# Reordering of the attention pipeline in phase one: value projection moved to the head of the next trip, probability transposes and pre-stage steps re-interleaved on PE, ACT and DVE

A Trainium2 kernel in raw Bass, reviewed for correctness before it was run.

## The reference

~~~python
import numpy as np
import jax
import jax.numpy as jnp
def _softmax(x, axis=-1):
    return jax.nn.softmax(x, axis=axis)
def _gelu(x):
    return jax.nn.gelu(x, approximate=True)
def _silu(x):
    return jax.nn.silu(x)
def _sigmoid(x):
    return jax.nn.sigmoid(x)
def _layernorm(x, axis=-1, eps=1e-05):
    m = jnp.mean(x, axis=axis, keepdims=True)
    v = jnp.var(x, axis=axis, keepdims=True)
    return (x - m) / jnp.sqrt(v + eps)
def _scatter_add(tgt, idx, src, axis=0):
    return tgt.at[idx].add(src)
def _segment_sum(src, seg, n):
    return jax.ops.segment_sum(src, seg, n)
kernel_name = 'mk_early_fusion_d1_tok_img768_r4_2a2ab4'
def setup_inputs(seed: int=0):
    np.random.seed(seed)
    _w = jnp.asarray
    def _rec_inputs():
        import jax
        import jax.numpy as jnp
        _rk = jax.random.key(seed)
        x = -0.00016672 + 0.999947 * jax.random.normal(jax.random.fold_in(_rk, 1), (32, 3, 96, 96), jnp.float32)
        txt = -0.0020558 + 1.41328 * jax.random.normal(jax.random.fold_in(_rk, 2), (32, 128, 192), jnp.float32)
        return (x, txt)
    x, txt = _rec_inputs()
    def _L0_tok_setup():
        import jax, jax.numpy as jnp
        import numpy as np
        B, C, H, W = (64, 3, 96, 96)
        P = 16
        NH, NW = (H // P, W // P)
        N = NH * NW
        PATCH_DIM = C * P * P
        DIM = 192
        def _layernorm(x, g, b, eps=1e-05):
            mu = jnp.mean(x, axis=-1, keepdims=True)
            var = jnp.var(x, axis=-1, keepdims=True)
            return (x - mu) * jax.lax.rsqrt(var + eps) * g + b
        key = jax.random.key(seed)
        ks = jax.random.split(key, 8)
        img = jax.random.normal(ks[0], (B, C, H, W), dtype=jnp.float32)
        ln1_g = jnp.ones((PATCH_DIM,), jnp.float32)
        ln1_b = jnp.zeros((PATCH_DIM,), jnp.float32)
        W_lin = jax.random.normal(ks[1], (PATCH_DIM, DIM), jnp.float32) / np.sqrt(PATCH_DIM)
        b_lin = jnp.zeros((DIM,), jnp.float32)
        ln2_g = jnp.ones((DIM,), jnp.float32)
        ln2_b = jnp.zeros((DIM,), jnp.float32)
        pos_embedding = jax.random.normal(ks[2], (1, N + 1, DIM), jnp.float32)
        cls_token = jax.random.normal(ks[3], (1, 1, DIM), jnp.float32)
        return {'img': img, 'ln1_g': ln1_g, 'ln1_b': ln1_b, 'W_lin': W_lin, 'b_lin': b_lin, 'ln2_g': ln2_g, 'ln2_b': ln2_b, 'pos_embedding': pos_embedding, 'cls_token': cls_token}
    _L0_tok_all = _L0_tok_setup()
    _L0_tok_in = {k: v for k, v in _L0_tok_all.items() if k in ('ln1_g', 'ln1_b', 'W_lin', 'b_lin', 'ln2_g', 'ln2_b', 'pos_embedding', 'cls_token')}
    del _L0_tok_all
    def _L0_attn_setup():
        import jax, jax.numpy as jnp
        import numpy as np
        import math
        B, S, D = (4, 1024, 192)
        key = jax.random.key(seed)
        ks = jax.random.split(key, 7)
        sc = 0.02
        return {'x': jax.random.normal(ks[0], (B, S, D), dtype=jnp.float32), 'Wq': jax.random.normal(ks[1], (D, D), dtype=jnp.float32) * sc, 'bq': jax.random.normal(ks[2], (D,), dtype=jnp.float32) * sc, 'Wk': jax.random.normal(ks[3], (D, D), dtype=jnp.float32) * sc, 'bk': jax.random.normal(ks[4], (D,), dtype=jnp.float32) * sc, 'Wv': jax.random.normal(ks[5], (D, D), dtype=jnp.float32) * sc, 'bv': jax.random.normal(ks[6], (D,), dtype=jnp.float32) * sc}
    _L0_attn_all = _L0_attn_setup()
    _L0_attn_in = {k: v for k, v in _L0_attn_all.items() if k in ('Wq', 'bq', 'Wk', 'bk', 'Wv', 'bv')}
    del _L0_attn_all
    def _L0_ffn_setup():
        import jax, jax.numpy as jnp
        import numpy as np
        E = 192
        H = 12
        D = E // H
        HID = 768
        NEXP = 4
        TOPK = 2
        EPS = 1e-05
        def _ln(x, g, b):
            m = jnp.mean(x, axis=-1, keepdims=True)
            v = jnp.mean(jnp.square(x - m), axis=-1, keepdims=True)
            return (x - m) * jax.lax.rsqrt(v + EPS) * g + b
        key = jax.random.key(seed)
        ks = jax.random.split(key, 10)
        s = 0.02
        return {'x': jax.random.normal(ks[0], (8, 256, E), jnp.float32), 'ln1_g': jnp.ones((E,), jnp.float32), 'ln1_b': jnp.zeros((E,), jnp.float32), 'in_w': jax.random.normal(ks[1], (3 * E, E), jnp.float32) * s, 'in_b': jnp.zeros((3 * E,), jnp.float32), 'out_w': jax.random.normal(ks[2], (E, E), jnp.float32) * s, 'out_b': jnp.zeros((E,), jnp.float32), 'mlp_w1': jax.random.normal(ks[3], (E, HID), jnp.float32) * s, 'mlp_b1': jnp.zeros((HID,), jnp.float32), 'mlp_w2': jax.random.normal(ks[4], (HID, E), jnp.float32) * s, 'mlp_b2': jnp.zeros((E,), jnp.float32), 'ln2_g': jnp.ones((E,), jnp.float32), 'ln2_b': jnp.zeros((E,), jnp.float32), 'gate_w': jax.random.normal(ks[5], (NEXP, E), jnp.float32) * s, 'gate_b': jnp.zeros((NEXP,), jnp.float32), 'exp_w1': jax.random.normal(ks[6], (NEXP, E, HID), jnp.float32) * s, 'exp_b1': jnp.zeros((NEXP, HID), jnp.float32), 'exp_w2': jax.random.normal(ks[7], (NEXP, HID, E), jnp.float32) * s, 'exp_b2': jnp.zeros((NEXP, E), jnp.float32)}
    _L0_ffn_all = _L0_ffn_setup()
    _L0_ffn_in = {k: v for k, v in _L0_ffn_all.items() if k in ('ln1_g', 'ln1_b', 'in_w', 'in_b', 'out_w', 'out_b', 'mlp_w1', 'mlp_b1', 'mlp_w2', 'mlp_b2', 'ln2_g', 'ln2_b', 'gate_w', 'gate_b', 'exp_w1', 'exp_b1', 'exp_w2', 'exp_b2')}
    del _L0_ffn_all
    return {'x': x, 'txt': txt, 'L0_tok_ln1_g': _L0_tok_in['ln1_g'], 'L0_tok_ln1_b': _L0_tok_in['ln1_b'], 'L0_tok_W_lin': _L0_tok_in['W_lin'], 'L0_tok_b_lin': _L0_tok_in['b_lin'], 'L0_tok_ln2_g': _L0_tok_in['ln2_g'], 'L0_tok_ln2_b': _L0_tok_in['ln2_b'], 'L0_tok_pos_embedding': _L0_tok_in['pos_embedding'], 'L0_tok_cls_token': _L0_tok_in['cls_token'], 'L0_attn_Wq': _L0_attn_in['Wq'], 'L0_attn_bq': _L0_attn_in['bq'], 'L0_attn_Wk': _L0_attn_in['Wk'], 'L0_attn_bk': _L0_attn_in['bk'], 'L0_attn_Wv': _L0_attn_in['Wv'], 'L0_attn_bv': _L0_attn_in['bv'], 'L0_ffn_ln1_g': _L0_ffn_in['ln1_g'], 'L0_ffn_ln1_b': _L0_ffn_in['ln1_b'], 'L0_ffn_in_w': _L0_ffn_in['in_w'], 'L0_ffn_in_b': _L0_ffn_in['in_b'], 'L0_ffn_out_w': _L0_ffn_in['out_w'], 'L0_ffn_out_b': _L0_ffn_in['out_b'], 'L0_ffn_mlp_w1': _L0_ffn_in['mlp_w1'], 'L0_ffn_mlp_b1': _L0_ffn_in['mlp_b1'], 'L0_ffn_mlp_w2': _L0_ffn_in['mlp_w2'], 'L0_ffn_mlp_b2': _L0_ffn_in['mlp_b2'], 'L0_ffn_ln2_g': _L0_ffn_in['ln2_g'], 'L0_ffn_ln2_b': _L0_ffn_in['ln2_b'], 'L0_ffn_gate_w': _L0_ffn_in['gate_w'], 'L0_ffn_gate_b': _L0_ffn_in['gate_b'], 'L0_ffn_exp_w1': _L0_ffn_in['exp_w1'], 'L0_ffn_exp_b1': _L0_ffn_in['exp_b1'], 'L0_ffn_exp_w2': _L0_ffn_in['exp_w2'], 'L0_ffn_exp_b2': _L0_ffn_in['exp_b2']}
def reference(x, txt, L0_tok_ln1_g, L0_tok_ln1_b, L0_tok_W_lin, L0_tok_b_lin, L0_tok_ln2_g, L0_tok_ln2_b, L0_tok_pos_embedding, L0_tok_cls_token, L0_attn_Wq, L0_attn_bq, L0_attn_Wk, L0_attn_bk, L0_attn_Wv, L0_attn_bv, L0_ffn_ln1_g, L0_ffn_ln1_b, L0_ffn_in_w, L0_ffn_in_b, L0_ffn_out_w, L0_ffn_out_b, L0_ffn_mlp_w1, L0_ffn_mlp_b1, L0_ffn_mlp_w2, L0_ffn_mlp_b2, L0_ffn_ln2_g, L0_ffn_ln2_b, L0_ffn_gate_w, L0_ffn_gate_b, L0_ffn_exp_w1, L0_ffn_exp_b1, L0_ffn_exp_w2, L0_ffn_exp_b2):
    import jax
    import jax.numpy as jnp
    def _L0_tok_ref(img, ln1_g, ln1_b, W_lin, b_lin, ln2_g, ln2_b, pos_embedding, cls_token):
        import jax, jax.numpy as jnp
        import numpy as np
        B, C, H, W = (64, 3, 96, 96)
        P = 16
        NH, NW = (H // P, W // P)
        N = NH * NW
        PATCH_DIM = C * P * P
        DIM = 192
        def _layernorm(x, g, b, eps=1e-05):
            mu = jnp.mean(x, axis=-1, keepdims=True)
            var = jnp.var(x, axis=-1, keepdims=True)
            return (x - mu) * jax.lax.rsqrt(var + eps) * g + b
        b = img.shape[0]
        x = img.reshape(b, C, NH, P, NW, P)
        x = jnp.transpose(x, (0, 2, 4, 3, 5, 1))
        x = x.reshape(b, N, PATCH_DIM)
        x = _layernorm(x, ln1_g, ln1_b)
        x = jnp.einsum('bnp,pd->bnd', x, W_lin) + b_lin
        x = _layernorm(x, ln2_g, ln2_b)
        cls = jnp.broadcast_to(cls_token, (b, 1, DIM))
        x = jnp.concatenate([cls, x], axis=1)
        x = x + pos_embedding[:, :N + 1]
        return x
    def _L0_attn_ref(x, Wq, bq, Wk, bk, Wv, bv):
        import jax, jax.numpy as jnp
        import numpy as np
        import math
        B, S, D = (4, 1024, 192)
        q = jnp.einsum('bsd,ed->bse', x, Wq) + bq
        k = jnp.einsum('bsd,ed->bse', x, Wk) + bk
        v = jnp.einsum('bsd,ed->bse', x, Wv) + bv
        scale = 1.0 / math.sqrt(x.shape[-1])
        scores = jnp.einsum('bsd,btd->bst', q, k) * scale
        return jnp.einsum('bst,btd->bsd', scores, v)
    def _L0_ffn_ref(x, ln1_g, ln1_b, in_w, in_b, out_w, out_b, mlp_w1, mlp_b1, mlp_w2, mlp_b2, ln2_g, ln2_b, gate_w, gate_b, exp_w1, exp_b1, exp_w2, exp_b2):
        import jax, jax.numpy as jnp
        import numpy as np
        E = 192
        H = 12
        D = E // H
        HID = 768
        NEXP = 4
        TOPK = 2
        EPS = 1e-05
        def _ln(x, g, b):
            m = jnp.mean(x, axis=-1, keepdims=True)
            v = jnp.mean(jnp.square(x - m), axis=-1, keepdims=True)
            return (x - m) * jax.lax.rsqrt(v + EPS) * g + b
        B, N, _ = x.shape
        h = _ln(x, ln1_g, ln1_b)
        qkv = h @ in_w.T + in_b
        q, k, v = jnp.split(qkv, 3, axis=-1)
        q = q.reshape(B, N, H, D)
        k = k.reshape(B, N, H, D)
        v = v.reshape(B, N, H, D)
        scores = jnp.einsum('bqhd,bkhd->bhqk', q, k) / jnp.sqrt(jnp.float32(D))
        attn = jax.nn.softmax(scores, axis=-1)
        ctx = jnp.einsum('bhqk,bkhd->bqhd', attn, v).reshape(B, N, E)
        x = x + ctx @ out_w.T + out_b
        x = x + jax.nn.gelu(x @ mlp_w1 + mlp_b1, approximate=False) @ mlp_w2 + mlp_b2
        xm = _ln(x, ln2_g, ln2_b)
        logits = xm @ gate_w.T + gate_b
        topv, topi = jax.lax.top_k(logits, TOPK)
        gates = jax.nn.softmax(topv, axis=-1)
        onehot = jax.nn.one_hot(topi, NEXP, dtype=x.dtype)
        comb = jnp.einsum('bnk,bnke->bne', gates, onehot)
        moe_out = jnp.zeros_like(x)
        for e in range(NEXP):
            he = jax.nn.gelu(xm @ exp_w1[e] + exp_b1[e], approximate=False)
            oe = he @ exp_w2[e] + exp_b2[e]
            moe_out = moe_out + comb[..., e:e + 1] * oe
        return x + moe_out
    h = _L0_tok_ref(x, L0_tok_ln1_g, L0_tok_ln1_b, L0_tok_W_lin, L0_tok_b_lin, L0_tok_ln2_g, L0_tok_ln2_b, L0_tok_pos_embedding, L0_tok_cls_token)
    h = jnp.concatenate([h, txt], axis=1)
    h = h + _L0_attn_ref(_layernorm(h, axis=-1), L0_attn_Wq, L0_attn_bq, L0_attn_Wk, L0_attn_bk, L0_attn_Wv, L0_attn_bv)
    h = h + _L0_ffn_ref(_layernorm(h, axis=-1), L0_ffn_ln1_g, L0_ffn_ln1_b, L0_ffn_in_w, L0_ffn_in_b, L0_ffn_out_w, L0_ffn_out_b, L0_ffn_mlp_w1, L0_ffn_mlp_b1, L0_ffn_mlp_w2, L0_ffn_mlp_b2, L0_ffn_ln2_g, L0_ffn_ln2_b, L0_ffn_gate_w, L0_ffn_gate_b, L0_ffn_exp_w1, L0_ffn_exp_b1, L0_ffn_exp_w2, L0_ffn_exp_b2)
    return h
_drawn_inputs = setup_inputs
def setup_inputs(seed=0):
    import zlib
    import numpy as np
    out = dict(_drawn_inputs(seed))
    spreads = {'L0_tok_ln1_g': (1.0, 0.2),
     'L0_tok_ln1_b': (0.0, 0.269),
     'L0_tok_b_lin': (0.0, 0.1),
     'L0_tok_ln2_g': (1.0, 0.2),
     'L0_tok_ln2_b': (0.0, 0.1),
     'L0_ffn_ln1_g': (1.0, 0.6),
     'L0_ffn_ln1_b': (0.0, 0.8),
     'L0_ffn_in_b': (0.0, 0.682),
     'L0_ffn_out_b': (0.0, 0.445),
     'L0_ffn_mlp_b1': (0.0, 0.549),
     'L0_ffn_mlp_b2': (0.0, 0.398),
     'L0_ffn_ln2_g': (1.0, 0.6),
     'L0_ffn_ln2_b': (0.0, 0.8),
     'L0_ffn_gate_b': (0.0, 0.412),
     'L0_ffn_exp_b1': (0.0, 0.8),
     'L0_ffn_exp_b2': (0.0, 0.289)}
    factors = {'L0_attn_bq': 2.724,
     'L0_attn_bk': 2.902,
     'L0_attn_bv': 2.884,
     'L0_ffn_in_w': 8.0,
     'L0_ffn_out_w': 4.411,
     'L0_ffn_exp_w1': 2.723}
    for name, (base, spread) in spreads.items():
        noise = np.random.default_rng([zlib.crc32(name.encode()), seed]).standard_normal(out[name].shape)
        drawn = base * np.exp(spread * noise) if base else spread * noise
        out[name] = jnp.asarray(drawn.astype(out[name].dtype))
    for name, factor in factors.items():
        out[name] = (out[name] * factor).astype(out[name].dtype)
    return out
~~~

## The kernel before

This version passed the check below.

Parts that the change does not touch are left out, as marked.

~~~python
from contextlib import ExitStack
import numpy as np
import concourse.bass as bass
from concourse import mybir
F32 = mybir.dt.float32
F32R = mybir.dt.float32r
ALU = mybir.AluOpType
ACT = mybir.ActivationFunctionType
AX_X = mybir.AxisListType.X
P = 128
B = 32
NPATCH = 36
NIMG = NPATCH + 1
NTXT = 128
S = NIMG + NTXT
D = 192
DA = D + 1
PD = 768
HID = 768
NH = 12
HD = D // NH
NE = 4
NF = NE + 1
PAIRS = B // 2
KP = PD // P
KH = HID // P
KD = (128, 64)
KA = (128, 65)
EPS = 1e-5
TB = 120
TG = 4
GT = TB * TG
GROUPS = B * S // GT
assert GROUPS * GT == B * S
PXW = NTXT + 64 + S
HEAD_SCALE = float(HD) ** -0.5
# ... lines 37 to 48 left out
def build_program(nc, a, out):
    ctx = ExitStack()
    def sem(name):
        return ctx.enter_context(nc.semaphore(name))
    def sb(stack, name, shape, dt=F32):
        return stack.enter_context(nc.sbuf_tensor(name, shape, dt))
    h1d = nc.dram_tensor("h1_scratch", [B, S, D], F32, kind="Internal").ap()
    x1d = nc.dram_tensor("x1_scratch", [B, S, D], F32, kind="Internal").ap()
    PS = ctx.enter_context(nc.psum_tensor("PS", [P, 8, 512], F32))
# ... lines 58 to 71 left out
    AT = sb(one, "AT", [P, 2, DA])
# ... lines 73 to 83 left out
    XP = sb(one, "XP", [P, PD])
    XN = sb(one, "XN", [P, PD])
    XNT = sb(one, "XNT", [P, KP, P])
    Y = sb(one, "Y", [P, D])
    Y2 = sb(one, "Y2", [P, D])
    H = sb(one, "H", [P, 3, D])
    XA = sb(one, "XA", [P, 3, DA])
    XAT = sb(one, "XAT", [P, 2, 2, D])
    GS = sb(one, "GS", [P, 2, 2, DA])
    T1 = sb(one, "T1", [P, 2, 2, D])
    PM = sb(one, "PM", [P, 2, 2, D])
    H1 = sb(one, "H1", [P, 3, D])
    U = sb(one, "U", [P, 3, D])
    UB = sb(one, "UB", [P, 3, D])
    Z = sb(one, "Z", [P, 3, D])
    ZT = sb(one, "ZT", [P, 2, 2, D])
    QK = sb(one, "QK", [P, 6, 2, D])
    VX = sb(one, "VX", [P, 2, 2, NH, 32])
    PX = sb(one, "PX", [P, 2, 3, PXW])
    PT = sb(one, "PT", [P, 6, 3, 2 * D])
    CT = sb(one, "CT", [P, 3, 3 * P])
    rec = sb(one, "rec", [P, 3, NH])
    CN = sb(one, "CN", [P, 3, D])
    CNT = sb(one, "CNT", [P, 2, 3 * P])
# ... lines 108 to 134 left out
    X = sb(two, "X", [TB, TG, D])
    HH = sb(two, "HH", [TB, TG, D])
    ACC = sb(two, "ACC", [TB, TG, D])
    X2 = sb(two, "X2", [TB, TG, D])
    Z2 = sb(two, "Z2", [TB, TG, D])
    XH = sb(two, "XH", [P, GT], F32R)
    XL = sb(two, "XL", [P, GT], F32R)
    XS = sb(two, "XS", [P, GT], F32R)
    GF = sb(two, "GF", [P, 3, GT])
    GH = sb(two, "GH", [P, 2, KH, GT], F32R)
    GL = sb(two, "GL", [P, 2, KH, GT], F32R)
# ... lines 146 to 189 left out
    qk_ps = sem("qk_ps")
    qk_ready = sem("qk_ready")
    v_ps = sem("v_ps")
    v_ready = sem("v_ready")
    score_ps = sem("score_ps")
    max_ready = sem("max_ready")
    prob_ready = sem("prob_ready")
    probT_ps = sem("probT_ps")
    probT_dve_ready = sem("probT_dve_ready")
    probT_act_ready = sem("probT_act_ready")
    ctxT_ps = sem("ctxT_ps")
    ctxT_ready = sem("ctxT_ready")
# ... lines 202 to 232 left out
    out_stored = sem("out_stored")
    def probT_views(g):
        u, c = g // 3, g % 3
        t, half = u // 2, u % 2
# ... lines 237 to 242 left out
    NCONST = 49
    NVEC = 14
# ... lines 245 to 387 left out
            if x1_before is not None:
                pool.wait_ge(x1_ready, x1_before)
            for t in range(3):
                last = nc.gpsimd.tensor_tensor(UB[:, t, :], U[:, t, :], ob[:, :], ALU.add)
            last.then_inc(ub_ready, 1)
        pre(0, None)
        with pool.Fori(0, PAIRS - 1) as i:
            pre(i + 1, i + 1)
        pool.wait_ge(x1_ready, PAIRS)
        nc.gpsimd.memset(onesf[:, :], 1.0).then_inc(phase_done, 1)
        nc.gpsimd.memset(tri[:, :, :], 1.0).then_inc(pool_step, 1)
        pool.wait_ge(pool_step, 5)
        nc.gpsimd.affine_select(out=tri[:, :, :], in_=tri[:, :, :], compare_op=ALU.is_gt, fill=0.0, base=0,
                                pattern=[[1, NE], [-1, NE]], channel_multiplier=0).then_inc(pool_step, 1)
        pool.wait_ge(pool_step, 6)
        with pool.Fori(0, GROUPS) as n:
            pool.wait_ge(var2_ready, n + 1)
            nc.gpsimd.tensor_tensor(rs2[:, :], ve2[:, :], eps_half[0:TB, 0:TG], ALU.pow).then_inc(rstd2_ready, 1)
            pool.wait_ge(out_stored, n * 16 + 1)
            nc.gpsimd.tensor_tensor(ACC[:, :, :], X2[:, :, :], HH[:, :, :], ALU.add).then_inc(acc_init, 1)
    @block.scalar
    def _(act):
        def copy(dst, src, scale=1.0):
            return nc.scalar.activation(dst, src, ACT.Copy, scale=scale)
        act.wait_ge(setup_ps, 1)
        copy(AT[:, 0, :], PS[:, 0, 0:DA], float(D) ** -0.5)
        copy(AT[0:65, 1, :], PS[0:65, 0, DA:2 * DA], float(D) ** -0.5).then_inc(setup_act, 1)
        act.wait_ge(setup_ps, 4)
        copy(vbT[:, 0, :], PS[:, 5, 0:P])
        copy(vbT[0:64, 1, :], PS[0:64, 5, P:2 * P]).then_inc(setup_act, 1)
        def transposed(dst, bank, rows, ready):
            copy(dst[:, 0, :, :], PS[:, bank, 0:2 * D].rearrange("p (b c) -> p b c", b=2))
            copy(dst[0:rows, 1, :, :], PS[0:rows, bank + 1, 0:2 * D].rearrange("p (b c) -> p b c", b=2)).then_inc(ready, 1)
        def exps(i, u):
            act.wait_ge(max_ready, i * 6 + u + 1)
            if u >= 2:
                act.wait_ge(probT_ps, i * 18 + 3 * (u - 2) + 3)
            for c in range(3):
                for r in range(2):
                    to = r * (NTXT + 64)
                    last = nc.scalar.activation(PX[:, u % 2, c, to:to + S], PS[:, 2 * (u % 2) + r, c * S:(c + 1) * S], ACT.Exp,
                                                bias=nb[:, u, 3 * r + c:3 * r + c + 1], scale=HEAD_SCALE)
            last.then_inc(prob_ready, 1)
        def probsT(i, u):
            for g in range(3 * u, 3 * u + 3):
                if g % 2:
                    act.wait_ge(probT_ps, i * 18 + g + 1)
                    copy(*probT_views(g)).then_inc(probT_act_ready, 1)
        def xnT(j):
            act.wait_ge(xnT_ps, j + 1)
            copy(XNT[:, 0:4, :], PS[:, 6, :].rearrange("p (k c) -> p k c", k=4))
            copy(XNT[:, 4:6, :], PS[:, 7, 0:2 * P].rearrange("p (k c) -> p k c", k=2)).then_inc(xnT_ready, 1)
        def xaT(j):
            act.wait_ge(xaT_ps, j + 1)
            transposed(XAT, 6, 65, xaT_ready)
        def lin_mat(j, step):
            dst, w = ((GS, DA), (T1, D), (PM, D))[step]
            for b in range(2):
                act.wait_ge(lin_mat_ps, j * 6 + 2 * step + b + 1)
                copy(dst[:, b, 0, 0:w], PS[:, 6 + b, 0:w])
                copy(dst[0:65, b, 1, 0:w], PS[0:65, 6 + b, w:2 * w]).then_inc(lin_mat_ready, 1)
        def zT(j):
            act.wait_ge(zT_ps, j + 1)
            transposed(ZT, 6, 64, zT_ready)
        def qk(j):
            for m in range(6):
                act.wait_ge(qk_ps, j * 6 + m + 1)
                nc.scalar.activation(QK[:, m, :, :], PS[:, 6 + m % 2, 0:2 * D].rearrange("p (b c) -> p b c", b=2),
                                     ACT.Identity, bias=qkb[:, m:m + 1], scale=1.0).then_inc(qk_ready, 1)
        def contextsT(i):
            for b in range(2):
                act.wait_ge(ctxT_ps, i * 3 + b + 1)
                src = PS[:, b, 0:2 * D].rearrange("p (c q) -> p c q", c=2)
                copy(CT[:, 0:2, P * b:P * b + P], src[:, :, 0:P])
                copy(CT[:, 0:2, 2 * P + 64 * b:2 * P + 64 * b + 64], src[:, :, P:D]).then_inc(ctxT_ready, 1)
            act.wait_ge(ctxT_ps, i * 3 + 3)
            src = PS[:, 2, 0:2 * D].rearrange("p (b q) -> p b q", b=2)
            copy(CT[:, 2, 0:2 * P].rearrange("p (b q) -> p b q", b=2), src[:, :, 0:P])
            copy(CT[:, 2, 2 * P:3 * P].rearrange("p (b q) -> p b q", b=2), src[:, :, P:D]).then_inc(ctxT_ready, 1)
        def normedT(i):
            act.wait_ge(cnT_ps, i + 1)
            copy(CNT[:, 0, :], PS[:, 0, 0:3 * P])
            copy(CNT[0:64, 1, :], PS[0:64, 1, 0:3 * P]).then_inc(cnT_ready, 1)
        def body(i, j):
            core, pre = i is not None, j is not None
            core and exps(i, 0)
            pre and xnT(j)
            core and exps(i, 1)
            core and probsT(i, 0)
            core and exps(i, 2)
            core and probsT(i, 1)
            pre and xaT(j)
            core and exps(i, 3)
            pre and lin_mat(j, 0)
            core and probsT(i, 2)
            core and exps(i, 4)
            pre and lin_mat(j, 1)
            core and probsT(i, 3)
            core and exps(i, 5)
            pre and lin_mat(j, 2)
            core and probsT(i, 4)
            core and probsT(i, 5)
            core and contextsT(i)
            pre and zT(j)
            core and normedT(i)
            pre and qk(j)
        body(None, 0)
        with act.Fori(0, PAIRS - 1) as i:
            body(i, i + 1)
        body(PAIRS - 1, None)
        act.wait_ge(x1_ready, PAIRS)
        nc.scalar.activation(ones33[:, :], ident[0:33, 0:TB], ACT.Copy, scale=0.0, bias=1.0).then_inc(phase_done, 1)
        act.wait_ge(vec_in, NVEC * 16)
        act.wait_ge(phase_done, 4)
        for f in range(NF):
            act.wait_ge(raw_in[f % 2], (f // 2 + 1) * 64)
            for k in range(2):
                nc.scalar.activation(w1r[:, f, 2 * k, :], rw1[:, f % 2, k, :], ACT.Copy, scale=(g2c[:, k:k + 1] if f else 1.0))
            copy(w2r[:, f, :, 0:D], rw2[:, f % 2, :, :]).then_inc(hi_ready, 1)
        def split_high(i, q):
            act.wait_ge(actT_ps, i * 2 + q + 1)
            copy(XH[:, :], PS[:, 0, 0:GT])
            copy(XS[0:64, :], PS[0:64, 1, 0:GT]).then_inc(actT_hi, 1)
        def gelus(n, slot):
            for m in range(KH):
                q = slot * KH + m
                act.wait_ge(up_ps, n * (NF * KH) + q + 1)
                act.wait_ge(hid_ready, n * (NF * KH) + q + 1)
                nc.scalar.activation(GF[:, q % 3, :], PS[:, 2 + q % 2, 0:GT], ACT.Gelu,
                                     bias=b1c[:, slot, m:m + 1], scale=1.0).then_inc(gelu_ready, 1)
        with act.Fori(0, GROUPS) as n:
            split_high(n, 0)
            gelus(n, 0)
            split_high(n, 1)
            act.wait_ge(ldiff_ready, n + 1)
            nc.scalar.activation(lex[:, :, :], ldf[:, :, :], ACT.Exp).then_inc(lexp_ready, 1)
            for slot in range(1, NF):
                gelus(n, slot)
    @block.vector
    def _(dve):
        steps = Steps(dve_step, dve)
        tt, ts, cp = nc.vector.tensor_tensor, nc.vector.tensor_scalar, nc.vector.tensor_copy
        stt = nc.vector.scalar_tensor_tensor
        dve.wait_ge(const_in, NCONST * 16)
        cp(lnp_rep[:, :, :], lnp_b[:, :].unsqueeze(2).to_broadcast([P, KP, P]))
        cp(fb_rep[:, 0, :], fb[:, 0:1].to_broadcast([P, P]))
        cp(fb_rep[0:64, 1, :], fb[0:64, 1:2].to_broadcast([64, P])).then_inc(setup_dve, 1)
        tt(b2m[:, :], b2m[:, :], clsb[:, :], ALU.add)
        dve.wait_ge(setup_ps, 3)
# ... lines 537 to 567 left out
            stats(j, 1, lambda c: XP[:, c * PD // 2:(c + 1) * PD // 2], 1, True)
        def patch_normed(j):
            normed(j, 1, lambda t: XP[:, :], lambda t: XN[:, :], 1).then_inc(xn_ready, 1)
        def token_stats(j):
            dve.wait_ge(tok_ps, j + 1)
            steps.link(tt(Y[:, :], PS[:, 6, 0:D], lin_bias[:, :], ALU.add))
            stats(j, 2, lambda t: Y[:, :], 1)
        def tokens(j):
            dve.wait_ge(rstd_ready, j * 5 + 2)
            steps.link(stt(Y2[:, :], Y[:, :], mv[:, 1, 0, 0:1], g2m[:, :], ALU.subtract, ALU.mult))
            steps.link(stt(H[:, 2, :], Y2[:, :], rs[:, 1, 0:1], b2m[:, :], ALU.mult, ALU.add))
            dve.wait_ge(txt_in, j * 16 + 16)
            stats(j, 3, lambda t: H[:, t, :], 3)
        def lin_in(j):
            normed(j, 3, lambda t: H[:, t, :], lambda t: XA[:, t, 0:D], 3).then_inc(xa_ready, 1)
        def lin_out(j):
            dve.wait_ge(lin_ps, j + 1)
            dve.wait_ge(h1_stored, j * 48 + 1)
            tt(H1[:, 0:2, :], PS[:, 6, 0:2 * D].rearrange("p (t d) -> p t d", t=2), H[:, 0:2, :], ALU.add)
            tt(H1[:, 2, :], PS[:, 7, 0:D], H[:, 2, :], ALU.add).then_inc(h1_ready, 1)
            dve.wait_ge(h1_ready, j + 1)
            stats(j, 4, lambda t: H1[:, t, :], 3)
        def u_stats(j, ub_before):
            if ub_before is not None:
                dve.wait_ge(ub_ready, ub_before)
            normed(j, 4, lambda t: H1[:, t, :], lambda t: U[:, t, :], 3).then_inc(u_ready, 1)
            dve.wait_ge(u_ready, j + 1)
            stats(j, 5, lambda t: U[:, t, :], 3)
        def z_out(j):
            normed(j, 5, lambda t: U[:, t, :], lambda t: Z[:, t, :], 3).then_inc(z_ready, 1)
        def values(j):
            dve.wait_ge(v_ps, j + 1)
            cp(VX[:, 0, :, :, 0:HD], PS[:, 6, 0:2 * D].rearrange("p (b h e) -> p b h e", b=2, h=NH))
            for r in range(2):
                dst = VX[64 * r:64 * r + NIMG, 1, :, :, 0:HD].rearrange("p b (g r) e -> p (b g) r e", r=2)[:, :, r, :]
                src = PS[0:NIMG, 7, 0:2 * D].rearrange("p (g r e) -> p g r e", r=2, e=HD)[:, :, r, :]
                last = cp(dst, src)
            last.then_inc(v_ready, 1)
        def maxima(i, u):
            dve.wait_ge(score_ps, i * 6 + u + 1)
            src = PS[:, 2 * (u % 2):2 * (u % 2) + 2, 0:3 * S].rearrange("p a (s k) -> p a s k", s=3)
            steps.link(nc.vector.tensor_reduce(mx[:, u, :].rearrange("p (a s) -> p a s", a=2), src, AX_X, ALU.max))
            ts(nb[:, u, :], mx[:, u, :], -HEAD_SCALE, None, ALU.mult).then_inc(max_ready, 1)
        def probsT(i, u):
            for g in range(3 * u, 3 * u + 3):
                if g % 2 == 0:
                    dve.wait_ge(probT_ps, i * 18 + g + 1)
                    cp(*probT_views(g)).then_inc(probT_dve_ready, 1)
        def contexts(i):
            for t in range(3):
                dve.wait_ge(ctx_ps, i * 3 + t + 1)
                src = PS[:, 3 + t, 0:NH * 32].rearrange("p (h e) -> p h e", h=NH)
                steps.link(nc.vector.reciprocal(rec[:, t, :], src[:, :, HD]))
                tt(CN[:, t, :].rearrange("p (h e) -> p h e", h=NH), src[:, :, 0:HD],
                   rec[:, t, :].unsqueeze(2).to_broadcast([P, NH, HD]), ALU.mult).then_inc(ctx_ready, 1)
        def x1_out(i):
            dve.wait_ge(proj_ps, i + 1)
            dve.wait_ge(ub_ready, i + 1)
            dve.wait_ge(x1_stored, i * 48 + 1)
            tt(X1[:, 0:2, :], PS[:, 2, 0:2 * D].rearrange("p (t d) -> p t d", t=2), UB[:, 0:2, :], ALU.add)
            tt(X1[:, 2, :], PS[:, 3, 0:D], UB[:, 2, :], ALU.add).then_inc(x1_ready, 1)
        def body(i, j):
            core, pre = i is not None, j is not None
            pre and patch_stats(j)
            core and maxima(i, 0)
            pre and patch_normed(j)
            core and maxima(i, 1)
            core and probsT(i, 0)
            core and maxima(i, 2)
            pre and token_stats(j)
            core and probsT(i, 1)
            pre and tokens(j)
            core and maxima(i, 3)
            pre and lin_in(j)
            core and probsT(i, 2)
            core and maxima(i, 4)
            core and probsT(i, 3)
            core and maxima(i, 5)
            core and probsT(i, 4)
            pre and lin_out(j)
            core and probsT(i, 5)
            pre and u_stats(j, j if core else None)
            pre and z_out(j)
            core and contexts(i)
            core and x1_out(i)
            pre and values(j)
        body(None, 0)
        before = steps.base + steps.k
        N_STEPS = 22
        with dve.Fori(0, PAIRS - 1) as i:
            steps.at(before + i * N_STEPS)
            body(i, i + 1)
            assert steps.k == N_STEPS, steps.k
        steps.at(before + (PAIRS - 1) * N_STEPS)
        body(PAIRS - 1, None)
        steps.at(steps.base + steps.k)
        dve.wait_ge(x1_stored, PAIRS * 48 + 1)
        dve.wait_ge(h1_stored, PAIRS * 48 + 1)
        steps.link(nc.vector.memset(b2r[:, :, :].bitcast(F32), 0.0))
        cp(comb[:, 0, 0:1], ident[0:TB, 0:1]).then_inc(phase_done, 2)
        dve.wait_ge(phase_done, 4)
        dve.wait_ge(vec_in, NVEC * 16)
        steps.link(cp(b2r[0:1, :, :], rb2[:, :, :]))
        tt(b2r[32:33, :, :], rb2[:, :, :], b2r[0:1, :, :].bitcast(F32), ALU.subtract)
        cp(b2rep[:, :, :], b2c[:, :].unsqueeze(2).to_broadcast([P, 2, P])).then_inc(bias_ready, 1)
        for k in range(2):
            steps.link(ts(gwr[:, 2 * k, :], gwf[:, k, :], g2c[:, k:k + 1], None, ALU.mult))
            stt(gwr[:, 2 * k + 1, :], gwf[:, k, :], g2c[:, k:k + 1], gwr[:, 2 * k, :].bitcast(F32), ALU.mult, ALU.subtract)
        for f in range(NF):
            dve.wait_ge(hi_ready, f + 1)
            for k in range(2):
                hi = w1r[:, f, 2 * k, :].bitcast(F32)
                if f:
                    stt(w1r[:, f, 2 * k + 1, :], rw1[:, f % 2, k, :], g2c[:, k:k + 1], hi, ALU.mult, ALU.subtract)
                else:
                    tt(w1r[:, f, 2 * k + 1, :], rw1[:, f % 2, k, :], hi, ALU.subtract)
            tt(w2r[:, f, :, D:2 * D], rw2[:, f % 2, :, :], w2r[:, f, :, 0:D].bitcast(F32), ALU.subtract).then_inc(lo_ready, 1)
        dve.wait_ge(bias_ps, NE + 2)
        tt(b1c[:, 1:NF, :], b1c[:, 1:NF, :], PS[:, 0, 0:NE * KH].rearrange("p (e k) -> p e k", e=NE), ALU.add)
        tt(gbb[:, :], gbb[:, :], PS[:, 1, 0:NE], ALU.add).then_inc(bias_ready, 1)
        cp(den[:, 0:1], ident[0:TB, 0:1]).then_inc(hid_ready, 3)
        cp(den[:, 1:2], ident[0:TB, 0:1]).then_inc(gelu_ready, 2)
        cp(den[:, 2:3], ident[0:TB, 0:1]).then_inc(down_read, 4)
        cp(den[:, 3:4], ident[0:TB, 0:1]).then_inc(out_stored, 1)
        def split_low(n, q):
            dve.wait_ge(actT_hi, n * 2 + q + 1)
            tt(XL[:, :], PS[:, 0, 0:GT], XH[:, :].bitcast(F32), ALU.subtract)
            tt(XS[64:P, :], PS[0:64, 1, 0:GT], XS[0:64, :].bitcast(F32), ALU.subtract).then_inc(actT_ready, 1)
        def hidden(n, slot):
            for m in range(KH):
                q = slot * KH + m
                dve.wait_ge(gelu_ready, n * (NF * KH) + q + 1 + 2)
                steps.link(cp(GH[:, slot % 2, m, :], GF[:, q % 3, :]))
                tt(GL[:, slot % 2, m, :], GF[:, q % 3, :], GH[:, slot % 2, m, :].bitcast(F32), ALU.subtract).then_inc(hid_ready, 1)
        def accumulate(n, slot):
            for t in range(TG):
# ... lines 704 to 708 left out
                if slot == NF - 1 and t == TG - 1:
                    dve.wait_ge(down_read, (n + 1) * (NF * TG) + 4)
                    cp(den[:, 0:1], den[:, 1:2]).then_inc(out_ready, 1)
        first = steps.base + steps.k
        N2 = 59
        with dve.Fori(0, GROUPS) as n:
# ... lines 715 to 721 left out
            steps.link(last)
            cp(den[:, 0:1], X2[:, 0, 0:1]).then_inc(down_read, 4)
            for t in range(TG):
                last = nc.vector.bn_stats(st2[:, t, :], X2[:, t, :])
# ... lines 726 to 762 left out
            accumulate(n, 3)
            accumulate(n, 4)
            assert steps.k == N2, steps.k
    @block.tensor
    def _(pe):
        def mm(o, l, r, start=True, stop=True):
            return nc.tensor.matmul(o, l, r, start=start, stop=stop)
        def tr(o, x, rows=P):
            return nc.tensor.transpose(o, x, ident[0:rows, 0:rows])
        pe.wait_ge(const_in, NCONST * 16)
        pe.wait_ge(ident_ready, 2)
        for m in range(2):
            for k in range(2):
                last = mm(PS[0:KA[m], 0, m * DA:(m + 1) * DA], wka[0:KD[k], k, P * m:P * m + KA[m]], wqa[0:KD[k], k, :], k == 0, k == 1)
        last.then_inc(setup_ps, 1)
        pe.wait_ge(setup_dve, 1)
        for k in range(KP):
            last = mm(PS[:, 2, 0:D], lnp_rep[:, k, :], wlin[:, k, :], k == 0, k == KP - 1)
        last.then_inc(setup_ps, 1)
        for m in range(6):
            for k in range(2):
                mm(PS[:, 3, m:m + 1], wqk[0:KD[k], k, m, :, :], fb[0:KD[k], k:k + 1], k == 0, k == 1)
        for k in range(2):
            last = mm(PS[:, 4, 0:D], fb_rep[0:KD[k], k, :], wv[0:KD[k], k, :], k == 0, k == 1)
        last.then_inc(setup_ps, 1)
        pe.wait_ge(setup_dve, 2)
        tr(PS[:, 5, 0:P], vb[:, 0:P])
        tr(PS[0:64, 5, P:2 * P], vb[:, P:D]).then_inc(setup_ps, 1)
        pe.wait_ge(setup_act, 2)
        for k in range(2):
            last = mm(PS[:, 6, 0:D], vbT[0:KD[k], k, :], ow[0:KD[k], k, :], k == 0, k == 1)
        last.then_inc(setup_ps, 1)
        pe.wait_ge(attn_const_ready, 1)
        def transpose_set(x, bank, rows, ps):
            for k in range(2):
                w = rows[k]
                o = PS[0:w, bank + k, 0:2 * D].rearrange("p (b c) -> p b c", b=2)
                for b in range(2):
                    tr(o[:, b, 0:P], x[:, b, P * k:P * k + w])
                last = tr(o[:, :, P:D], x[:, 2, P * k:P * k + w])
            last.then_inc(ps, 1)
        def scores(i, u):
            t = u // 2
            if u == 1:
                pe.wait_ge(v_ready, i + 1)
            if u >= 2:
                pe.wait_ge(prob_ready, i * 6 + u - 1)
            for c in range(3):
                for r in range(2):
                    j = 2 * (u % 2) + r
                    bank, col = 2 * (u % 2) + r, c * S
                    q, k = QK[32 * j:32 * j + HD, 2 * c, :, :], QK[32 * j:32 * j + HD, 2 * c + 1, :, :]
                    spans = ((0, 0, S),) if r == 0 else ((0, P, NIMG), (NIMG, 0, NTXT))
                    for at, key, n in spans:
                        if t < 2:
                            last = mm(PS[:, bank, col + at:col + at + n], q[:, t, 0:P], k[:, t, key:key + n])
                        else:
                            for b in range(2):
                                last = mm(PS[64 * b:64 * b + 64, bank, col + at:col + at + n], q[:, b, P:D], k[:, b, key:key + n])
            last.then_inc(score_ps, 1)
        def transpose_probs(i, u):
            pe.wait_ge(prob_ready, i * 6 + u + 1)
            for c in range(3):
                g = 3 * u + c
                if g >= 2:
                    if g % 2:
                        pe.wait_ge(probT_act_ready, i * 9 + g // 2)
                    else:
                        pe.wait_ge(probT_dve_ready, i * 9 + g // 2)
                for slot, col in enumerate((0, PXW - NTXT, NTXT)):
                    last = tr(PS[:, 4 + g % 2, P * slot:P * slot + P], PX[:, u % 2, c, col:col + P])
                last.then_inc(probT_ps, 1)
        def patches_T(j, core):
            pe.wait_ge(xn_ready, j + 1)
            if core:
                pe.wait_ge(v_ready, j)
            for k in range(KP):
                last = tr(PS[:, 6 + k // 4, P * (k % 4):P * (k % 4) + P], XN[:, P * k:P * k + P])
            last.then_inc(xnT_ps, 1)
        def patch_tokens(j):
            pe.wait_ge(xnT_ready, j + 1)
            for k in range(KP):
                last = mm(PS[:, 6, 0:D], XNT[:, k, :], wlin[:, k, :], k == 0, k == KP - 1)
            last.then_inc(tok_ps, 1)
        def lin_gram(j):
            pe.wait_ge(xa_ready, j + 1)
            transpose_set(XA, 6, KA, xaT_ps)
            pe.wait_ge(xaT_ready, j + 1)
            for b in range(2):
                for m in range(2):
                    o = PS[0:KA[m], 6 + b, m * DA:(m + 1) * DA]
                    mm(o, XA[:, b, P * m:P * m + KA[m]], XA[:, b, :], True, False)
                    last = mm(o, XA[64 * b:64 * b + NIMG, 2, P * m:P * m + KA[m]], XA[64 * b:64 * b + NIMG, 2, :], False, True)
                last.then_inc(lin_mat_ps, 1)
        def lin_product(j, step):
            for b in range(2):
                pe.wait_ge(lin_mat_ready, j * 6 + 2 * step + b + 1)
                for m in range(2):
                    for k in range(2):
                        l = (GS[0:KA[k], b, k, P * m:P * m + KA[m]], AT[0:KA[k], k, P * m:P * m + KA[m]])[step]
                        r = (wva[0:KA[k], k, :], T1[0:KA[k], b, k, :])[step]
                        last = mm(PS[0:KA[m], 6 + b, m * D:(m + 1) * D], l, r, k == 0, k == 1)
                last.then_inc(lin_mat_ps, 1)
        def lin_tokens(j):
            pe.wait_ge(lin_mat_ready, j * 6 + 6)
            for b in range(2):
                for k in range(2):
                    mm(PS[:, 6, b * D:(b + 1) * D], XAT[0:KA[k], k, b, 0:P], PM[0:KA[k], b, k, :], k == 0, k == 1)
                for k in range(2):
                    last = mm(PS[64 * b:64 * b + 64, 7, 0:D], XAT[0:KA[k], k, b, P:D], PM[0:KA[k], b, k, :], k == 0, k == 1)
            last.then_inc(lin_ps, 1)
        def z_T(j):
            pe.wait_ge(z_ready, j + 1)
            transpose_set(Z, 6, KD, zT_ps)
        def queries_keys(j):
            pe.wait_ge(zT_ready, j + 1)
            for m in range(6):
                if m >= 2:
                    pe.wait_ge(qk_ready, j * 6 + m - 1)
                for k in range(2):
                    last = mm(PS[:, 6 + m % 2, 0:2 * D], wqk[0:KD[k], k, m, :, :], ZT[0:KD[k], k, :, :], k == 0, k == 1)
                last.then_inc(qk_ps, 1)
        def values(j):
            pe.wait_ge(qk_ready, j * 6 + 6)
            for b in range(2):
                for k in range(2):
                    mm(PS[:, 6, b * D:(b + 1) * D], ZT[0:KD[k], k, b, 0:P], wv[0:KD[k], k, :], k == 0, k == 1)
                for k in range(2):
                    last = mm(PS[0:NIMG, 7, b * D:(b + 1) * D], ZT[0:KD[k], k, b, P:P + NIMG], wv[0:KD[k], k, :], k == 0, k == 1)
            last.then_inc(v_ps, 1)
        def contexts_T(i):
            pe.wait_ge(v_ready, i + 1)
            pe.wait_ge(probT_act_ready, i * 9 + 9)
            pe.wait_ge(probT_dve_ready, i * 9 + 9)
            for c, b in ((0, 0), (1, 0), (0, 1), (1, 1), (2, 0), (2, 1)):
                bank, col = (b, c * D) if c < 2 else (2, b * D)
                for k in range(2):
                    for j in range(4):
                        half, r = j // 2, j % 2
                        rows = slice(0, P) if k == 0 else slice(64 * r, 64 * r + NIMG)
                        last = mm(PS[32 * j:32 * j + 32, bank, col:col + D], VX[rows, k, b, 4 * c + j, :],
                                  PT[rows, 3 * half + c, r if k == 0 else 2, D * b:D * b + D], k == 0, k == 1)
                if c == 1 or (c, b) == (2, 1):
                    last.then_inc(ctxT_ps, 1)
        def contexts(i):
            pe.wait_ge(ctxT_ready, i * 3 + 3)
            for t in range(3):
                for c in range(3):
                    last = tr(PS[:, 3 + t, P * c:P * c + P], CT[:, c, P * t:P * t + P])
                last.then_inc(ctx_ps, 1)
        def normed_T(i):
            for t in range(3):
                pe.wait_ge(ctx_ready, i * 3 + t + 1)
                for k in range(2):
                    last = tr(PS[0:KD[k], k, P * t:P * t + P], CN[:, t, P * k:P * k + KD[k]])
            last.then_inc(cnT_ps, 1)
        def project(i):
            pe.wait_ge(cnT_ready, i + 1)
            for t in range(3):
                o = PS[:, 2, t * D:(t + 1) * D] if t < 2 else PS[:, 3, 0:D]
                for k in range(2):
                    last = mm(o, CNT[0:KD[k], k, P * t:P * t + P], ow[0:KD[k], k, :], k == 0, k == 1)
            last.then_inc(proj_ps, 1)
        def body(i, j):
            core, pre = i is not None, j is not None
            core and scores(i, 0)
            core and scores(i, 1)
            pre and patches_T(j, core)
            core and transpose_probs(i, 0)
            core and scores(i, 2)
            pre and patch_tokens(j)
            core and transpose_probs(i, 1)
            core and scores(i, 3)
            core and transpose_probs(i, 2)
            pre and lin_gram(j)
            core and scores(i, 4)
            pre and lin_product(j, 0)
            core and transpose_probs(i, 3)
            core and scores(i, 5)
            pre and lin_product(j, 1)
            core and transpose_probs(i, 4)
            pre and lin_tokens(j)
            core and transpose_probs(i, 5)
            core and contexts_T(i)
            pre and z_T(j)
            core and contexts(i)
            core and normed_T(i)
            pre and queries_keys(j)
            core and project(i)
            pre and values(j)
        body(None, 0)
        with pe.Fori(0, PAIRS - 1) as i:
            body(i, i + 1)
        body(PAIRS - 1, None)
        pe.wait_ge(phase_done, 4)
        pe.wait_ge(bias_ready, 1)
        for f in range(NF):
            pe.wait_ge(raw_in[f % 2], (f // 2 + 1) * 64)
            if f == 0:
                for k in range(2):
                    last = mm(PS[:, 1, 0:NE], b2rep[0:KD[k], k, :], gwf[0:KD[k], k, :], k == 0, k == 1)
                last.then_inc(bias_ps, 1)
                continue
            for m in range(KH):
                c = (f - 1) * KH + m
                for k in range(2):
                    last = mm(PS[:, 0, c:c + 1], rw1[0:KD[k], f % 2, k, P * m:P * m + P], b2c[0:KD[k], k:k + 1], k == 0, k == 1)
            last.then_inc(bias_ps, 2 if f == NF - 1 else 1)
        pe.wait_ge(lo_ready, NF)
        pe.wait_ge(bias_ready, 2)
        pe.wait_ge(out_stored, 1)
        def transpose_group(x, ps):
            for t in range(TG):
                for k in range(2):
                    last = tr(PS[0:KD[k], k, TB * t:TB * t + TB], x[:, t, P * k:P * k + KD[k]], TB)
            last.then_inc(ps, 1)
        def up(n, slot):
            for m in range(KH):
                q = slot * KH + m
                o = PS[:, 2 + q % 2, 0:GT]
                w = w1r[:, slot, :, P * m:P * m + P]
                pe.wait_ge(gelu_ready, n * (NF * KH) + q + 1)
                mm(o, w[:, 0, :], XH[:, :], True, False)
                mm(o, w[:, 0, :], XL[:, :], False, False)
                mm(o, w[:, 1, :], XH[:, :], False, False)
                mm(o, w[:, 2, :], XS[:, :], False, False)
                mm(o, w[0:64, 3, :], XS[0:64, :], False, True).then_inc(up_ps, 1)
        def down(n, slot):
            for t in range(TG):
                bank = PS[0:TB, 4 + t, :]
                if t == 0:
                    pe.wait_ge(hid_ready, n * (NF * KH) + (slot + 1) * KH + 3)
                pe.wait_ge(down_read, n * (NF * TG) + slot * TG + t + 1)
# ... lines 996 to 1026 left out
_RENAMED = {
# ... lines 1028 to 1035 left out
_TRANSPOSED = {"WvT": "L0_attn_Wv", "in_wT": "L0_ffn_in_w", "out_wT": "L0_ffn_out_w", "gate_wT": "L0_ffn_gate_w"}
def kernel(**inputs):
# ... lines 1038 to 1051 left out
    for name, v in laid.items():
        arrays[f"in_{name}"] = v
        args[name] = nc.dram_tensor(f"in_{name}", v.shape, _mybir.dt.from_np(v.dtype), kind="ExternalInput").ap()
    out = nc.dram_tensor("out", (32, 165, 192), _mybir.dt.from_np(_np.dtype("float32")), kind="ExternalOutput").ap()
# ... lines 1056 to 1059 left out
~~~

## The change

The change shortens stalls in the software-pipelined loop over pairs, where the attention core of pair `i` overlaps the preparation of pair `j = i + 1`. The value projection becomes the first filler work of the core part, behind `scores(i, 0)`. The probability transposes of sets 0, 4 and 5 are now split on PE, and the evacuations are placed by group index, so that PE, ACT and DVE alternate more finely. `lin_gram` is split into `tokens_T` and `lin_gram`, so that score work can run while ACT copies the transposed tokens out.

~~~diff
--- before.py
+++ after.py
@@ -427,13 +427,12 @@
                     to = r * (NTXT + 64)
                     last = nc.scalar.activation(PX[:, u % 2, c, to:to + S], PS[:, 2 * (u % 2) + r, c * S:(c + 1) * S], ACT.Exp,
                                                 bias=nb[:, u, 3 * r + c:3 * r + c + 1], scale=HEAD_SCALE)
             last.then_inc(prob_ready, 1)
-        def probsT(i, u):
-            for g in range(3 * u, 3 * u + 3):
-                if g % 2:
-                    act.wait_ge(probT_ps, i * 18 + g + 1)
-                    copy(*probT_views(g)).then_inc(probT_act_ready, 1)
+        def probsT(i, *gs):
+            for g in gs:
+                act.wait_ge(probT_ps, i * 18 + g + 1)
+                copy(*probT_views(g)).then_inc(probT_act_ready, 1)
         def xnT(j):
             act.wait_ge(xnT_ps, j + 1)
             copy(XNT[:, 0:4, :], PS[:, 6, :].rearrange("p (k c) -> p k c", k=4))
             copy(XNT[:, 4:6, :], PS[:, 7, 0:2 * P].rearrange("p (k c) -> p k c", k=2)).then_inc(xnT_ready, 1)
@@ -470,24 +469,25 @@
             copy(CNT[0:64, 1, :], PS[0:64, 1, 0:3 * P]).then_inc(cnT_ready, 1)
         def body(i, j):
             core, pre = i is not None, j is not None
             core and exps(i, 0)
+            core and exps(i, 1)
             pre and xnT(j)
-            core and exps(i, 1)
-            core and probsT(i, 0)
+            core and probsT(i, 1)
             core and exps(i, 2)
-            core and probsT(i, 1)
+            core and probsT(i, 3, 5)
+            core and exps(i, 3)
+            core and probsT(i, 7)
+            core and exps(i, 4)
+            core and probsT(i, 9, 11)
             pre and xaT(j)
-            core and exps(i, 3)
+            core and exps(i, 5)
             pre and lin_mat(j, 0)
-            core and probsT(i, 2)
-            core and exps(i, 4)
+            core and probsT(i, 13)
             pre and lin_mat(j, 1)
-            core and probsT(i, 3)
-            core and exps(i, 5)
+            core and probsT(i, 15)
             pre and lin_mat(j, 2)
-            core and probsT(i, 4)
-            core and probsT(i, 5)
+            core and probsT(i, 17)
             core and contextsT(i)
             pre and zT(j)
             core and normedT(i)
             pre and qk(j)
@@ -607,13 +607,12 @@
             dve.wait_ge(score_ps, i * 6 + u + 1)
             src = PS[:, 2 * (u % 2):2 * (u % 2) + 2, 0:3 * S].rearrange("p a (s k) -> p a s k", s=3)
             steps.link(nc.vector.tensor_reduce(mx[:, u, :].rearrange("p (a s) -> p a s", a=2), src, AX_X, ALU.max))
             ts(nb[:, u, :], mx[:, u, :], -HEAD_SCALE, None, ALU.mult).then_inc(max_ready, 1)
-        def probsT(i, u):
-            for g in range(3 * u, 3 * u + 3):
-                if g % 2 == 0:
-                    dve.wait_ge(probT_ps, i * 18 + g + 1)
-                    cp(*probT_views(g)).then_inc(probT_dve_ready, 1)
+        def probsT(i, *gs):
+            for g in gs:
+                dve.wait_ge(probT_ps, i * 18 + g + 1)
+                cp(*probT_views(g)).then_inc(probT_dve_ready, 1)
         def contexts(i):
             for t in range(3):
                 dve.wait_ge(ctx_ps, i * 3 + t + 1)
                 src = PS[:, 3 + t, 0:NH * 32].rearrange("p (h e) -> p h e", h=NH)
@@ -630,28 +629,29 @@
             core, pre = i is not None, j is not None
             pre and patch_stats(j)
             core and maxima(i, 0)
             pre and patch_normed(j)
+            core and values(i)
             core and maxima(i, 1)
             core and probsT(i, 0)
             core and maxima(i, 2)
+            core and probsT(i, 2)
             pre and token_stats(j)
-            core and probsT(i, 1)
+            core and probsT(i, 4)
             pre and tokens(j)
             core and maxima(i, 3)
+            core and probsT(i, 6)
             pre and lin_in(j)
-            core and probsT(i, 2)
+            core and probsT(i, 8)
             core and maxima(i, 4)
-            core and probsT(i, 3)
+            core and probsT(i, 10)
             core and maxima(i, 5)
-            core and probsT(i, 4)
+            core and probsT(i, 12, 14, 16)
             pre and lin_out(j)
-            core and probsT(i, 5)
             pre and u_stats(j, j if core else None)
             pre and z_out(j)
             core and contexts(i)
             core and x1_out(i)
-            pre and values(j)
         body(None, 0)
         before = steps.base + steps.k
         N_STEPS = 22
         with dve.Fori(0, PAIRS - 1) as i:
@@ -802,8 +802,10 @@
                 last = tr(o[:, :, P:D], x[:, 2, P * k:P * k + w])
             last.then_inc(ps, 1)
         def scores(i, u):
             t = u // 2
+            if u == 0:
+                pe.wait_ge(qk_ready, i * 6 + 6)
             if u == 1:
                 pe.wait_ge(v_ready, i + 1)
             if u >= 2:
                 pe.wait_ge(prob_ready, i * 6 + u - 1)
@@ -819,12 +821,13 @@
                         else:
                             for b in range(2):
                                 last = mm(PS[64 * b:64 * b + 64, bank, col + at:col + at + n], q[:, b, P:D], k[:, b, key:key + n])
             last.then_inc(score_ps, 1)
-        def transpose_probs(i, u):
-            pe.wait_ge(prob_ready, i * 6 + u + 1)
-            for c in range(3):
+        def transpose_probs(i, u, cs=range(3)):
+            for c in cs:
                 g = 3 * u + c
+                if c == 0:
+                    pe.wait_ge(prob_ready, i * 6 + u + 1)
                 if g >= 2:
                     if g % 2:
                         pe.wait_ge(probT_act_ready, i * 9 + g // 2)
                     else:
@@ -843,11 +846,12 @@
             pe.wait_ge(xnT_ready, j + 1)
             for k in range(KP):
                 last = mm(PS[:, 6, 0:D], XNT[:, k, :], wlin[:, k, :], k == 0, k == KP - 1)
             last.then_inc(tok_ps, 1)
-        def lin_gram(j):
+        def tokens_T(j):
             pe.wait_ge(xa_ready, j + 1)
             transpose_set(XA, 6, KA, xaT_ps)
+        def lin_gram(j):
             pe.wait_ge(xaT_ready, j + 1)
             for b in range(2):
                 for m in range(2):
                     o = PS[0:KA[m], 6 + b, m * DA:(m + 1) * DA]
@@ -925,32 +929,36 @@
             last.then_inc(proj_ps, 1)
         def body(i, j):
             core, pre = i is not None, j is not None
             core and scores(i, 0)
+            core and values(i)
             core and scores(i, 1)
             pre and patches_T(j, core)
-            core and transpose_probs(i, 0)
+            core and transpose_probs(i, 0, (0, 1))
             core and scores(i, 2)
+            core and transpose_probs(i, 0, (2,))
             pre and patch_tokens(j)
             core and transpose_probs(i, 1)
             core and scores(i, 3)
             core and transpose_probs(i, 2)
+            core and scores(i, 4)
+            core and transpose_probs(i, 3)
+            pre and tokens_T(j)
+            core and scores(i, 5)
             pre and lin_gram(j)
-            core and scores(i, 4)
+            core and transpose_probs(i, 4, (0, 1))
             pre and lin_product(j, 0)
-            core and transpose_probs(i, 3)
-            core and scores(i, 5)
+            core and transpose_probs(i, 4, (2,))
+            core and transpose_probs(i, 5, (0,))
             pre and lin_product(j, 1)
-            core and transpose_probs(i, 4)
+            core and transpose_probs(i, 5, (1, 2))
             pre and lin_tokens(j)
-            core and transpose_probs(i, 5)
             core and contexts_T(i)
+            core and contexts(i)
             pre and z_T(j)
-            core and contexts(i)
             core and normed_T(i)
             pre and queries_keys(j)
             core and project(i)
-            pre and values(j)
         body(None, 0)
         with pe.Fori(0, PAIRS - 1) as i:
             body(i, i + 1)
         body(PAIRS - 1, None)
~~~

## The check

The check is the build for the chip, then a run in the instruction-level simulator with its race detector on. The run must end, and the outputs must be finite and agree with the reference within bounds. The ways it can end:

A. it passes
B. a data race: two accesses to the same memory (SBUF, PSUM or DRAM) that nothing orders, a PSUM bank conflict among them
C. a semaphore race: a wait that different increments can meet, or an increment or clear that is not ordered with a wait and can change what the wait sees
D. deadlock or hang: instructions wait on each other for ever, whether the build finds the cycle, the simulator stops, or the run times out
E. NaN or inf turns up in an output or on the way
F. wrong values: finite, but they differ from the reference by more than the check allows
G. a read of memory that was never written or still holds another tile's data, or an access out of bounds
H. the build refuses the kernel: no space, an operand or instruction that the hardware rules do not allow, or a check of the builder such as low-precision accumulation
I. the chip stops the program with an error

## The review, before the run

**Value projection, riskiest move.** Banks 6 and 7 last held `queries_keys(i)`, read by ACT `qk(i)`. PE `values` waits `qk_ready, i*6+6` before writing. DVE reads after `v_ps, i+1`. The next writer, `patches_T(j, core)`, waits `v_ready, j`, which is `i+1`. `body(None, 0)` runs no values, and the loop plus the last body run 16.

`scores(i, 0)` used to rely on the wait inside `values`; it now has its own `qk_ready, i*6+6`.

`scores(i, 1)` overwrites banks 2 and 3, which `x1_out(i-1)` read. DVE still runs `x1_out(i-1)` before `values(i)`, so `v_ready, i+1` covers it. `scores(i, 0)` uses banks 0 and 1, drained by `normedT(i-1)`; PE `project(i-1)` waited on `cnT_ready`.

VX is rewritten only after `v_ps, i+1`, behind `contexts_T(i-1)` on PE. ZT is rewritten only after `zT_ps, j+1`, behind `values(i)`.

**Banks 4 and 5, groups 0 to 17.** ACT copies 1, 3, 5, 7, 9, 11, 13, 15, 17; DVE copies 0, 2, ..., 16. That is nine each in ascending order, matching `i*9 + g//2` and the `i*9+9` waits of `contexts_T`. Groups 0 and 1 need no wait: `normed_T(i-1)` waited for all three `ctx_ready` counts. The split sets keep the `prob_ready` wait, since `c == 0` is always issued first.

**PX and banks 0 to 3.** `exps(u)` for u = 2..5 waits `probT_ps` 3, 6, 9, 12, exactly the end of the transposes of `u-2`. `scores(u)` waits for `exps(u-2)`. `contexts_T` writes banks 0 to 2 after group 12 waited for `exps(4)` and group 15 for `exps(5)`.

`contexts(i)` now precedes `z_T(j)`. Its banks 3 to 5 are already drained by `exps(5)` and the two nine-counts.

**Deadlock trace (least trusted place).**
- Group 2 needs DVE copy 0, which precedes `maxima(2)`. `exps(2)` needs group 2, which follows `scores(2)`. No cycle.
- Group 8 needs DVE copy 6, after `maxima(3)`; `scores(3)` was issued earlier.
- Group 10 needs DVE copy 8, after `lin_in(j)`, which needs only Pool's rstd and earlier tokens.
- Group 11 needs ACT copy 9, behind `exps(4)`; that needs `maxima(4)` and `scores(4)`, both before this point.
- `tokens_T` needs `xa_ready`, given before DVE copy 8. `xaT` needs only `tokens_T`. `exps(5)` then needs `scores(5)`, which follows `tokens_T` on PE.
- Group 14 needs DVE copy 12. Group 15 needs ACT copy 13, after `lin_mat(j, 0)`, and `lin_gram` is already issued.
- `lin_product(j, 1)` needs `lin_mat(j, 1)`, after copy 13. Groups 16 and 17 need copies 14 and 15. `lin_tokens` needs `lin_mat(j, 2)`, after copy 15.
- `lin_out` sits after copy 16, whose group PE issues before `lin_tokens`.
- At the tail, `contextsT`, `zT`, `normedT`, `qk` on ACT match `contexts_T`, `contexts`, `z_T`, `normed_T`, `queries_keys`, `project` on PE. DVE does `z_out` before `contexts`.
- The last body, without pre steps, drains in the same order.

**Banks 6 and 7 in the pre stage.** `tokens_T` follows `xa_ready`, which comes after the Y read of bank 6. `lin_gram` waits `xaT_ready`; each product waits its own `lin_mat_ready`. Score work between them touches other banks.

**Other checks.**
- Neither `values` nor `probsT` uses `steps.link`, so `N_STEPS = 22` holds.
- Pool's UB handshake with `x1_ready` and `u_stats` is unchanged.
- No `start` clears an open group, as the Trainium skill's PSUM page requires.
- Each group's transposes and destination are unchanged, so the numerics are the same.
- Phase two starts on the same `x1_ready` and `phase_done` counts.

The hidden DMA and Pool code could depend on `v_ready`, but nothing shown suggests it.

A 90%, B 4%, C 1%, D 3%, E 0.5%, F 0.5%, G 0.5%, H 0.5%, I 0%.

Forecast: A.

## The result

The version passed the check.

## An earlier try

An earlier version of this change failed with a data race:

~~~text
RaceCondition: Single-core race (core 0)
WRITE(QK) without proper synchronization with prior op READ(QK) which is PE instruction #103, but this WRITE is only synchronized with PE instructions through #94.
Prior Instruction I-1966 :  PE Matmult out=[dt.float32@PS_set+330:[[4096, 128], [1, 165]]] in=[dt.float32@QK_set+1920:[[2304, 16], [1, 165]], dt.float32@QK_set+1536:[[2304, 16], [1, 128]]] start_tensor_calc=True stop_tensor_calc=True tile_size=(32, 128) tile_position=(0, 0) 
Current Instruction I-409 : ACT Activation wait:S[qk_ps]>=5 out=[dt.float32@QK_set+1536:[[2304, 128], [1, 384]]] in=[dt.float32@PS_set+3072:[[4096, 128], [1, 384]], dt.float32@qkb_set+4:[[6, 128], [1, 1]], 1, 0] func=ActivationFunctionType.Identity  update:S[qk_ready]++1
~~~

From that version to this one:

~~~diff
--- before.py
+++ after.py
@@ -797,18 +797,20 @@
             for k in range(2):
                 w = rows[k]
                 o = PS[0:w, bank + k, 0:2 * D].rearrange("p (b c) -> p b c", b=2)
                 for b in range(2):
                     tr(o[:, b, 0:P], x[:, b, P * k:P * k + w])
                 last = tr(o[:, :, P:D], x[:, 2, P * k:P * k + w])
             last.then_inc(ps, 1)
         def scores(i, u):
             t = u // 2
+            if u == 0:
+                pe.wait_ge(qk_ready, i * 6 + 6)
             if u == 1:
                 pe.wait_ge(v_ready, i + 1)
             if u >= 2:
                 pe.wait_ge(prob_ready, i * 6 + u - 1)
             for c in range(3):
                 for r in range(2):
                     j = 2 * (u % 2) + r
                     bank, col = 2 * (u % 2) + r, c * S
                     q, k = QK[32 * j:32 * j + HD, 2 * c, :, :], QK[32 * j:32 * j + HD, 2 * c + 1, :, :]
~~~

## Which parts matter

Each of these was run through the same check:

- the change without its part at lines 431 to 489 (from `def probsT(i, u):`) of the kernel before: deadlocked ("DeadlockException: Deadlock detected! / simulate(): machine quiescent with 9 timeline(s) still parked — deadlock: /   core 0 I-1129: parked on SemWait { wait: SyncWait { sync_type: semaphore, id: 137, ant_name: Some("probT_ps"), wait_mode: sem_ge_reg, wait_value: None, wait_reg: Some("DVE_tmp_1126") }, receive_overhead_ns: 7 }")

## Why

**QK blocks 4 and 5: the earlier try decides.** Before the change, PE `values(j)` closed each trip. Its `pe.wait_ge(qk_ready, j * 6 + 6)` therefore stood ahead of the next `scores`. After the move, `scores(i, 0)` comes first.

On `qk_ready`, `queries_keys` waits for no more than `j * 6 + m - 1`, which at `m = 5` means four copies, blocks 0 to 3. The earlier try had no further wait on `qk_ready` between that and the next `scores(i, 0)`.

The message fits exactly. The ACT write waits `S[qk_ps]>=5` and writes `QK_set+1536`. Block `m` starts at element `m * 384`, so that is `j = 0`, `m = 4`. The PE read takes `QK_set+1536` and `+1920`, blocks 4 and 5, and writes column 330, so `c = 2`, `r = 0` of `scores(0, 0)`.

The counts agree too. PE #94 ends `m = 4`, two matmuls follow for `m = 5`, and the seventh score matmul is #103. PE read block 4 before ACT had written it.

The added `pe.wait_ge(qk_ready, i * 6 + 6)` under `if u == 0` closes this.

**ACT order against PE order: the run with a part left out decides.** In the old ACT body, `xaT(j)` stands before `exps(i, 3)`. In the new PE body, `transpose_probs(i, 3)` stands before `tokens_T(j)`.
- ACT at `xaT(j)` waits for `xaT_ps`, which `tokens_T(j)` raises further down PE's code.
- PE at `transpose_probs(i, 3)` waits for `prob_ready, i * 6 + 4`, which `exps(i, 3)` raises further down ACT's code.

Neither can advance. Traced on, DVE passes `maxima(i, 4)` and stops at `probsT(i, 10)`. This fits the printed DVE register wait on `probT_ps`. The message prints one of nine parked timelines, so the PE and ACT ends come from the code.

The new ACT body runs `exps(i, 3)`, group 7, `exps(i, 4)`, groups 9 and 11, and only then `xaT(j)`. That matches PE.

**Banks 6 and 7 around `values(i)`.** The same `qk_ready` count shows that ACT has read the last `qk` outputs. `patches_T` waits `v_ready, j`, which equals `i + 1`, before overwriting. On PE `scores(i, 1)` stands ahead of it and has already waited for the same count, so removing the wait in `patches_T` alone would change nothing here; without both, transposes could land under DVE's read (not run).

**Banks 2 and 3.** `x1_out(i - 1)` reads them on DVE, which runs in order ahead of `values(i)`. The `v_ready, i + 1` wait at `u == 1` therefore also covers `scores(i, 1)`. Placing DVE's `values(i)` before `x1_out(i - 1)` would remove that cover (not run).

**Banks 4 and 5.** Even groups use bank 4 and DVE; odd groups use bank 5 and ACT. The new argument lists give nine each in ascending order, so `i * 9 + g // 2` still names the copy of group `g - 2`. A dropped group `g` would leave PE's wait at group `g + 2`, or for the last two groups an `i * 9 + 9` wait, one count short (not run).

**Split of `transpose_probs`.** The `prob_ready` wait sits on `c == 0`, and every split issues `c = 0` first. Later pieces follow it on the same engine.

**Not settled.** Part of the DVE, Pool and DMA code is left out. Whether the new order shortens the stalls is not shown.

## On a chip

The pass says nothing about speed, which is the aim of the reordering; nothing shown measures it. It also leaves the real timing of shared PSUM banks untried on a chip, where the Trainium skill's PSUM page says two engines in one bank and quadrant at the same time raise an error; the semaphore order read from the code is what keeps them apart.

## The review in hindsight

The forecast was right. One deciding step was the line "`scores(i, 0)` used to rely on the wait inside `values`; it now has its own `qk_ready, i*6+6`." That is exactly the wait whose absence made the earlier try fail. The review gave the new count but not the reason for it. Counting that `queries_keys` guarantees only blocks 0 to 3, while `c = 2` reads blocks 4 and 5, would have shown why the line is needed.

The deadlock trace leaves one edge unstated. It says "`xaT` needs only `tokens_T`", but PE reaches `tokens_T` only after `transpose_probs(i, 3)`, which waits for `exps(i, 3)`. So `xaT` also needs `exps(i, 3)` earlier on ACT. The new ACT body satisfies this, and the bullet on group 11 had already traced through `exps(4)`, so the conclusion stands, but this is the edge that the run without the ACT part closed into a cycle. Reading the two bodies side by side shows it.

## What to carry to other kernels

When a step moves to another place in an engine's queue, list every wait inside it and ask which later instructions relied on that wait; give each one that the move leaves uncovered its own, as `scores(i, 0)` needed for `qk_ready`. When in-order engines hand work back and forth, reorder their bodies together: a wait depends on the producer and on everything queued before that producer. Write the orders side by side and look for a crossing such as `xaT` before `exps(i, 3)` against `transpose_probs(i, 3)` before `tokens_T`.
